# A change to a kernel

A Trainium2 kernel in raw Bass. Each change is traced through the code before it is run; then its result is given, and at the end why.

## The inputs

From the reference program:

~~~python
kernel_name = 'mk_gnn_resnorm_d1_gnn_r8_15c3ff'
~~~

The reference program's inputs, by name, type and shape:

~~~text
x: float32 [1250, 768]
src: int32 [41250]
dst: int32 [41250]
edge_weight1: float32 [41250, 1]
L0_gnn_W_ah: float32 [768, 768]
L0_gnn_b_ah: float32 [768]
L0_gnn_W0: float32 [768, 768]
L0_gnn_a_src0: float32 [4, 192]
L0_gnn_a_dst0: float32 [4, 192]
L0_gnn_b0: float32 [768]
L0_gnn_W1: float32 [768, 768]
L0_gnn_a_src1: float32 [4, 192]
L0_gnn_a_dst1: float32 [4, 192]
L0_gnn_b1: float32 [768]
L0_gnn_W2: float32 [768, 768]
L0_gnn_a_src2: float32 [4, 192]
L0_gnn_a_dst2: float32 [4, 192]
L0_gnn_b2: float32 [768]
L0_gnn_W_out: float32 [2304, 768]
L0_gnn_b_out: float32 [768]
~~~

## The kernel

This version passes the check below. Parts that the changes do not touch are left out, as marked.

~~~python
from contextlib import ExitStack
import concourse.bass as bass
from concourse import mybir
N, D = 1250, 768
LAYERS, HEADS = 3, 4
C = D // HEADS
EDGES = 41250
SLOPE = 0.2
EPS = 1e-05
PT = 125
NT = N // PT
KP = 128
KT = D // KP
LH = LAYERS * HEADS
WD = 12
NW = -(-N // WD)
NP = NW * WD
MC = NT * WD
UNITS = [(w, min(w + 2, NW)) for w in range(0, NW, 2)]
NU = len(UNITS)
BANKS = [(w, min(w + 4, NW)) for w in range(0, NW, 4)]
NG = len(BANKS)
CPW = 4
EPR = 2
SLOT = KP * CPW
# ... lines 26 to 28 left out
GE = 33
GP = EDGES // (PT * GE)
PASSES = -(-EDGES // MORE)
BLOCKS = CPW // EPR * 2
BATCHES = [(0, 4, 4), (4, 8, 12), (12, 20, 24), (24, 32, 40), (40, 52, 60), (60, 76, 84), (84, 96, NW)]
WIDEST = max(z - a for a, m, z in BATCHES)
ONES = 3
RING = 250
# ... lines 37 to 48 stand in the diff
HW = C + 1
PAIRS = LH // 2
DEFER = LH - 3
# ... lines 52 to 66 stand in the diff
HEAD_START = 3
SPLIT = range(8, 15)
FEAT = 6
# ... lines 70 to 72 left out
PK = 2 * C // KP
WO_ORDER = list(range(HI_FIRST)) + list(SPLIT) + [k for k in range(HI_FIRST, LAYERS * KT) if k not in SPLIT]
OK = LAYERS * KT
PSLOTS = 5
XSLOTS = 2
VSLOTS = 3
NOBODY = -3.0e38
ROWS16 = (slice(0, 112), slice(112, PT))
HUGE = 1.0e30
# ... lines 82 to 90 stand in the diff
    return min(2 * bank_of(b) + 3, NU - 1)
def in_block(d):
    return min(d // PT, NT - 1)
def batch_of(w):
    return [i for i, (a, z) in enumerate(BATCHES) if a <= w < z][0]
def gnn_program(nc, x, xT_rows, dst, edges, W_ah, b_ah, W_all, a_all, b_all, W_out, b_out, out):
# ... lines 97 to 100 left out
    h_dram = nc.dram_tensor("h_dram", (N, LH, C), f32).ap()
    as_dram = nc.dram_tensor("as_dram", (LH, N), f32).ap()
    u_dram = nc.dram_tensor("u_dram", (2 * LH, N), f32).ap()
    xs_dram = nc.dram_tensor("xs_dram", (NT, KP, OK, PT), f32).ap()
    with ExitStack() as ctx:
        def sb(name, shape, dt=f32):
# ... lines 107 to 113 left out
        R_CNT = region("R_CNT", 6304)
        R_W = region("R_W", 11440)
        R_X1 = region("R_X1", 7504)
        R_XIN = region("R_XIN", 7616)
        R_MASK = region("R_MASK", 6256)
        R_HOUT = region("R_HOUT", 2 * D)
        R_ROWS = region("R_ROWS", OK * D - 6256 - 2 * D)
        R_EXP = region("R_EXP", 5000)
        assert at["R_W"] == at["R_CNT"] + 4 * 6304
        assert at["R_ROWS"] == at["R_MASK"] + 4 * (6256 + 2 * D)
        def rounded(name, region, start, shape):
            return nc.alloc_sbuf_tensor_at(name, [128, *shape], f32r, offset=at[region] + 4 * start)
        def view(region, start, rows, shape, dt=f32):
            size = 1
            for s in shape:
                size *= s
            words = size * (2 if dt in (f16, bf16, u16) else 4) // 4
            v = region[0:rows, start:start + words]
            if dt != f32:
                v = v.bitcast(dt)
            names = "abcd"[:len(shape)]
            if len(shape) > 1:
                v = v.rearrange(f"p ({' '.join(names)}) -> p {' '.join(names)}",
                                **dict(zip(names[1:], shape[1:])))
            return v, start + words
        cntT, _ = view(R_CNT, 0, PT, (NT, NP), u16)
        mask, _ = view(R_MASK, 0, PT, (NT, N), bf16)
# ... lines 141 to 153 left out
        reach_g, o = view(R_CNT, o, PT, (2, NW, 2), f16)
        reach, o = view(R_CNT, o, PT, (2, NW))
# ... lines 156 to 176 stand in the diff
        keys, o = view(R_EXP, o, KP, (NW, BLOCKS * EPR), f16)
        cols, o = view(R_EXP, o, KP, (PT * EPR,), f16)
        win_at, o = view(R_EXP, o, KP, (NW,))
        Wa, o = view(R_EXP, o, KP, (2, C), bf16)
        key_e, o = view(R_EXP, o, KP, (2 * CPW * WIDEST,))
        key_room = (key_e, key_j, key_t)
        e8_more, o = view(R_EXP, o, KP, (1, MORE_CPW, 2), i32)
        keys_more, o = view(R_EXP, o, KP, (1, 2 * MORE_CPW), f16)
# ... lines 185 to 193 stand in the diff
        w_raw = [view(R_W, w_at[n][1], KP, (KT, w_wide[n]))[0][:, :, 0:HALF] for n in range(PARTS)]
        asB, o = view(R_ROWS, 0, KP, (2, N))
        masked, o = view(R_ROWS, o, PT, (2, N), bf16)
        z, o = view(R_ROWS, o, PT, (2, NT, LH))
# ... lines 198 to 204 stand in the diff
        expo, _ = view(R_EXP, o, PT, (XSLOTS, N))
        uB1, o = view(R_X1, 0, KP, (2, N))
        uB = [uB0, uB1]
        masked2, o = view(R_X1, o, PT, (LATE_ROOM, N), bf16)
        uT2, o = view(R_X1, o, 2 * LH, (N,))
        z2, o = view(R_X1, o, PT, (2, NT, LH))
        att, o = view(R_XIN, 0, PT, (NT, 2 * C))
        xsT, _ = view(R_XIN, o, KP, (PK, N))
        Wo_sb = nc.alloc_sbuf_tensor_at("Wo_sb", [128, OK, D], f32, offset=at["R_MASK"])[:]
        Wo_hi = rounded("Wo_hi", "R_CNT", 0, (OK, D))
        Wo_lo = rounded("Wo_lo", "R_MASK", 0, (OK, D))
        xs_first, _ = view(R_EXP, 0, KP, (OK, PT))
        xs_raw = [view(R_W, 7576, KP, (OK, PT))[0], view(R_X1, 0, KP, (OK, PT))[0]]
        xs_hi = [rounded("xs_hi0", "R_XIN", 0, (OK, PT)), rounded("xs_hi1", "R_X1", 2504, (OK, PT))]
        xs_lo = [rounded("xs_lo0", "R_XIN", 2256, (OK, PT)), rounded("xs_lo1", "R_X1", 4760, (OK, PT))]
        early = OK - PK
        xf_hi = rounded("xf_hi", "R_EXP", 2504, (len(SPLIT), PT))
        xf_lo = rounded("xf_lo", "R_EXP", SPLIT[0] * PT, (len(SPLIT), PT))
        xf_raw = xs_first[:, SPLIT[0]:SPLIT[-1] + 1]
        xres, _ = view(R_W, 9832, PT, (2, D))
        yt, o = view(R_EXP, 2504, PT, (2, D))
        boB, _ = view(R_EXP, o, PT, (D,))
        yo, _ = view(R_XIN, 4512, PT, (2, D))
        h_outs, _ = view(R_HOUT, 0, 128, (2, D))
        h_out = h_outs[0:PT]
        ident = sb("ident", [128, 128])
        ident16 = sb("ident16", [128, 128], f16)
# ... lines 232 to 238 stand in the diff
        def score_columns(n, w):
            return w[n][:, :, HALF:w_wide[n]].rearrange("p k (w h) -> p k w h", w=2)
        s08 = sb("s08", [PT, NT, LH])
        s02 = sb("s02", [PT, NT, LH])
        amax = sb("amax", [PT, NT, LH])
# ... lines 244 to 256 left out
        ps = ctx.enter_context(nc.psum_tensor("ps", [128, 8 * BANK], f32))
        bank = lambda b: ps[:, b * BANK:(b + 1) * BANK]
        def out_at(q, t):
            return t * 256 + (3 * BANK if q == 1 and t >= 4 else 0)
        OWN_FIRST = list(range(4, NT)) + list(range(4))
# ... lines 262 to 268 stand in the diff
            first_in late_hi late_lo bo_in wo_hi wo_used wo_lo xf_hi xf_lo xs_hi xs_lo res_used y_ps y_sum stat_done std_done yo_ready chain pchain amax_done""".split()
        S = {n: sem(n) for n in names}
        x0_in = [sem(f"x0_in{i}") for i in range(G0_PARTS)]
        x_in = [sem(f"x_in{g}") for g in range(len(GROUPS))]
        wah_in = [sem(f"wah_in{m}") for m in range(KT)]
# ... lines 274 to 281 left out
        a_in = [sem(f"a_in{l}") for l in range(LAYERS)]
        wv_in = [sem(f"wv_in{i}") for i in range(VSLOTS)]
# ... lines 284 to 291 left out
        def w_half(n):
            return W_all[n // 2].rearrange("(k p) f -> p k f", p=KP)[:, :, n % 2 * HALF:(n % 2 + 1) * HALF]
# ... lines 294 to 296 left out
        def load_slots(eng, kind, w0, w1, signal):
            for a in range(w0, w1, 4):
                z = min(a + 4, w1)
                _, places = nc.values_load_multi_w_load_instructions(
                    table[0:1, a:z], engines=[kind], min_val=0, max_val=EDGES,
                    skip_runtime_bounds_check_because="the table holds EDGES less GE times a count of groups, 0 to EDGES / GE")
                for w, place in zip(range(a, z), places):
                    eng.dma_start(e8[:, w:w + 1].rearrange("p o i s -> p (o i s)"),
                                  edges[ds(place, SLOT)].rearrange("(p i) s -> p (i s)", i=CPW)).then_inc(signal, 16)
        @block.sync
        def _(sp):
            sp.dma_start(e_int, dst.rearrange("o (p e) -> p (o e)", p=PT)).then_inc(S["edges_in"], 16)
# ... lines 309 to 317 stand in the diff
                if i >= VSLOTS:
                    sp.wait_ge(S["v_made"], 2 * HEADS * (i - VSLOTS + 1))
                sp.dma_start(Wv[:, i % VSLOTS], W_all[l, k * KP:(k + 1) * KP]).then_inc(wv_in[i % VSLOTS], 16)
            sp.wait_ge(x0_in[G0_PARTS - 2], 16)
            load_a(0)
            for k in range(V_HEAD):
                load_v(0, k)
# ... lines 325 to 340 stand in the diff
                    sp.wait_ge(S["more_read"], t * NW + w + 1)
                    start = sp.value_load(table[0:1, ds(w, 1)], min_val=0, max_val=EDGES)
                    sp.dma_start(e8_more[:, 0].rearrange("p i s -> p (i s)"),
                                 edges[ds(start + t * MORE + SLOT, MORE)].rearrange("(p i) s -> p (i s)", i=MORE_CPW)
# ... lines 345 to 351 stand in the diff
                    sp.wait_ge(S["max_made"], NT * (hh - 1))
# ... lines 353 to 367 stand in the diff
            sp.wait_ge(S["u_stored"], 16)
            uu = u_dram.rearrange("(w h) n -> h w n", w=2)
            def load_u(p, q):
                sp.dma_start(uB[q], uu[ds(2 * p + q, 1)].broadcast_to((KP, 2, N))).then_inc(uB_in[q], 16)
            def load_h(p, q):
                for rows in ROWS16:
                    sp.dma_start(hB[rows, q, :, 0:C].rearrange("n t (o c) -> n t o c", o=1),
# ... lines 375 to 384 left out
            sp.wait_ge(S["h_ps"], NT * PARTS)
            load_u(0, 1)
            sp.wait_ge(h_stored[0], 32 * (LAYERS * NT // 2 + 1))
            sp.wait_ge(h_stored[1], 32 * (LAYERS * NT // 2 + 1))
# ... lines 389 to 398 left out
            def store_u(nth, h0, h1):
                sp.wait_ge(S["uT_sb"], (nth + 1) * len(GROUPS))
# ... lines 401 to 409 left out
            sp.wait_ge(S["u_used"], LH - 1)
            sp.dma_start(xs_first[:, 0:early], xs_dram[0, :, 0:early]).then_inc(S["first_in"], 16)
            sp.wait_ge(S["u_used"], LH)
# ... lines 413 to 426 left out
            sp.wait_ge(S["p_used"], PSLOTS + LH * NT)
            for t in range(2):
                load_res(t)
            sp.dma_start(boB, b_out.broadcast_to((PT, D))).then_inc(S["bo_in"], 16)
# ... lines 431 to 442 left out
        def _(pool):
# ... lines 444 to 473 left out
            pool.wait_ge(S["h_ps"], NT * (PARTS - 1))
            nc.gpsimd.memset(hB[:, :, :, C:HW], 1.0).then_inc(S["hB_ones"], 1)
# ... lines 476 to 485 left out
            pool.wait_ge(S["max_made"], LH * NT)
# ... lines 487 to 491 left out
        def _(act):
            def load_w_ah(m):
                act.dma_start(W_ah_sb[m].rearrange("p k f -> p (k f)"), W_ah[m]).then_inc(wah_in[m], 16)
            def load_x(g):
                t0, w = GROUPS[g]
                act.dma_start(xT[g].rearrange("p k n -> p (k n)"),
                              xT_rows[:, KT * PT * t0:KT * PT * (t0 + w)]).then_inc(x_in[g], 16)
            load_w_ah(0)
            for i in range(G0_PARTS):
                kk = slice(KT // G0_PARTS * i, KT // G0_PARTS * (i + 1))
                wide = GROUPS[0][1] * PT
                act.dma_start(xT[0][:, kk].rearrange("p k n -> p (k n)"),
                              xT_rows[:, kk.start * wide:kk.stop * wide]).then_inc(x0_in[i], 16)
            load_w_ah(1)
            def counts_out(i):
                w0, w1 = BANKS[i]
                d0, d1 = WD * w0, min(WD * w1, N)
                act.wait_ge(S["win_done"], min(2 * i + 2, NU))
                acc = bank(i % 2)[0:PT, 0:(w1 - w0) * MC].rearrange("p (x j) -> p j x", j=NT)
                nc.scalar.copy(cntT[:, :, d0:WD * w1], acc).then_inc(S["acc_free"], 1)
# ... lines 512 to 514 left out
                for a, z in ((d0, min(d1, turn)), (turn, d1)):
                    if a < z:
                        ins = nc.scalar.activation(stage[:, :, a % RING:a % RING + z - a], acc[:, :, a - d0:z - d0],
                                                   ACT.Relu, bias=1.0, scale=-1.0)
                ins.then_inc(S["stage_sb"], 1)
            def mask_out(out, first, signal):
                flat = out.rearrange("p o n -> p (o n)")
                nc.scalar.activation(flat[:, 0:8 * PT].rearrange("p (b n) -> p b n", b=2),
                                     ps[0:PT, first * BANK:(first + 2) * BANK].rearrange("p (b n) -> p b n", b=2)[:, :, 0:4 * PT],
# ... lines 524 to 529 stand in the diff
                act.wait_ge(S["turn_ps"], i + 1)
                nc.scalar.activation(x1T[:, m, o:o + w], bank(5 + i % 3)[:, 0:w], ACT.Relu, bias=b_ah_sb[:, m:m + 1])
                nc.scalar.activation(x1_hi[:, m, o:o + w], bank(5 + i % 3)[:, 0:w], ACT.Relu, bias=b_ah_sb[:, m:m + 1]
                                     ).then_inc(S["turn_sb"], 1)
# ... lines 534 to 540 stand in the diff
            for i in range(1, X1_HEAD // KT):
                x1_out(i)
            for un in range(NU):
                if un % 2 or un == NU - 1:
# ... lines 545 to 551 left out
            x1_out(x1_upto(NU - 1) // KT)
            act.wait_ge(S["mask_mm"], NT)
            mask_out(mask[:, NT - 1:NT], 2, S["mask_ready"])
            def round_w(n):
# ... lines 556 to 569 stand in the diff
                act.wait_ge(S["consts_made"], 5)
                more, each = passes(act)
# ... lines 572 to 580 left out
            act.sem_inc(h_stored[1], 32)
            def shifts_out(first, place):
# ... lines 583 to 592 stand in the diff
                for t in range(NT):
                    i, slot = 5 * c + t // 2, (5 * c + t // 2) % 2
# ... lines 595 to 601 stand in the diff
                                   bank((2 * c + t) % 4)[0:PT, 0:HALF]).then_inc(S["h_sb"], 1)
                    if t % 2:
# ... lines 604 to 608 left out
                                          ).then_inc(h_stored[slot], 16)
                    if t == RAW_AT and 1 <= n < PARTS - 1:
# ... lines 611 to 630 stand in the diff
                n = 2 * NT * p + r
                act.wait_ge(S["x_ready"], n + 1)
# ... lines 633 to 638 left out
            for n in range(PARTS):
                h_part(n)
            def head_out(p, q):
# ... lines 642 to 644 left out
                for t in range(NT):
                    o = out_at(q, t)
                    nc.scalar.activation(att[:, t, q * C:(q + 1) * C], ps[0:PT, o:o + C], ACT.Copy,
                                         scale=rinv[:, q, t:t + 1]).then_inc(S["out_evac"], 1)
            def features(p, k):
                if k == 0:
                    act.wait_ge(S["xs_free"], p + 1)
                    nc.scalar.copy(b_pair[:], b_all_sb[:, ds(PK * p, PK)]).then_inc(S["b_pair_sb"], 1)
# ... lines 653 to 657 left out
            def pair(p, last, nth=None):
# ... lines 659 to 669 left out
                if last:
                    act.wait_ge(S["p_ready"], LH * NT)
# ... lines 672 to 677 left out
            def round_wo(k):
                nc.scalar.copy(Wo_hi[:, k], Wo_sb[:, k]).then_inc(S["wo_hi"], 1)
# ... lines 680 to 688 left out
            act.wait_ge(S["p_used"], PSLOTS + LH * NT)
            nc.scalar.copy(xf_hi[:], xf_raw).then_inc(S["xf_hi"], 1)
# ... lines 691 to 693 left out
            nc.scalar.copy(xs_hi[1][:, 0:early], xs_raw[1][:, 0:early]).then_inc(S["xs_hi"], 1)
            act.wait_ge(S["attT_sb"], 9 * PAIRS + 1)
            nc.scalar.copy(xs_hi[1][:, early:OK], xsT[:, :, PT:2 * PT]).then_inc(S["late_hi"], 1)
            for k in WO_ORDER[HI_FIRST + len(SPLIT):]:
                round_wo(k)
            for t in range(NT):
                if 2 <= t + 1 < NT:
# ... lines 701 to 704 left out
                    nc.scalar.copy(xs_hi[(t + 1) % 2][:], xs_raw[(t + 1) % 2]).then_inc(S["xs_hi"], 1)
# ... lines 706 to 708 left out
        def _(dve):
# ... lines 710 to 722 left out
            groups = e_f.rearrange("p (g e) -> p g e", e=GE)
# ... lines 724 to 740 left out
            nc.vector.tensor_scalar(table[0:1, 0:NW], bank(3)[0:1, 0:NW], -float(GE), float(EDGES), ALU.mult, ALU.add
                                    ).then_inc(S["table_sb"], 1)
            def reduce_v(l, k):
                i = KT * l + k
                if k == 0:
                    dve.wait_ge(a_in[l], 16)
                dve.wait_ge(wv_in[i % VSLOTS], 16 * (i // VSLOTS + 1))
                for w in range(2):
                    for h in range(HEADS):
                        m = 2 * HEADS * i + HEADS * w + h
                        col = w * LH + l * HEADS + h
# ... lines 752 to 758 stand in the diff
                wide = count * chunks
                e8f = room[0][:, 0:2 * wide].rearrange("p (w s i) -> p w s i", w=count, s=2)
# ... lines 761 to 783 left out
            for i, (w0, mid, w1) in enumerate(BATCHES):
# ... lines 785 to 788 left out
                for un in range(w0 // 2, -(-w1 // 2)):
                    wa, wz = UNITS[un]
                    if un >= ONES:
                        dve.wait_ge(S["win_done"], un - ONES + 1)
# ... lines 793 to 804 left out
            def more_counts():
# ... lines 806 to 809 left out
                with dve.Fori(0, more) as t:
                    with dve.Fori(0, each) as w:
# ... lines 812 to 823 left out
                        acc = bank(7)[0:PT, 256:256 + MC].rearrange("p (x j) -> p j x", j=NT)
                        step(nc.vector.tensor_tensor(part, acc, part, ALU.add))
                        for second in range(2):
                            dve.wait_ge(S["more_mm"], 2 * nth + second + 1)
                            nc.vector.tensor_scalar(stage_more, cntT[:, :, ds(block_of(dve, w, second) * PT, PT)], 0.0, None,
# ... lines 829 to 835 stand in the diff
                dve.wait_ge(S["w_hi"], n + 1)
                nc.vector.tensor_tensor(Wl_lo[n][:, :, 0:HALF], w_raw[n], Wl_hi[n][:, :, 0:HALF].bitcast(f32), ALU.subtract
                                        ).then_inc(S["w_lo"], 1)
            def rest_v(n):
# ... lines 840 to 863 stand in the diff
            def shifts(h0, h1, z):
                ad = asad[:, :, LH + h0:LH + h1]
# ... lines 866 to 871 left out
                link(nc.vector.tensor_tensor(u[:, :, h0:h1], ad, z0, ALU.subtract))
                link(nc.vector.tensor_tensor(u[:, :, LH + h0:LH + h1], z1, z0, ALU.subtract))
# ... lines 874 to 887 left out
            def weight_tile(p, r):
                p, r = p + r // (2 * NT), r % (2 * NT)
                dve.wait_ge(S["exp_done"], 2 * NT * p + r + XSLOTS + 1)
                nc.vector.scalar_tensor_tensor(out=prob[r % PSLOTS], in0=prob[r % PSLOTS], scalar=HUGE,
                                               in1=cntT[:, r % NT, 0:N], op0=ALU.min, op1=ALU.mult
                                               ).then_inc(S["p_ready"], 1)
            def invert(p, q):
                dve.wait_ge(S["p_used"], 2 * NT * p + NT * (q + 1) + PSLOTS)
                dve.wait_ge(S["out_evac"], NT * (2 * p + q + 1) + 1)
                for t0, t1 in ((0, 4), (4, NT)):
                    o = out_at(q, t0)
                    ins = nc.vector.tensor_scalar(rsum[:, q, t0:t1], ps[0:PT, o:o + (t1 - t0) * 256]
                                                  .rearrange("p (t w) -> p t w", w=256)[:, :, C], 1e-16, None, ALU.add)
                ins.then_inc(S["rsum_sb"], 1)
# ... lines 902 to 914 stand in the diff
                    nc.vector.tensor_tensor_reduce(out=masked[:, i % 2], in0=mask[:, b], in1=asB[0:PT, hh % 2], scale=1.0,
                                                   scalar=NOBODY, op0=ALU.add, op1=ALU.max,
                                                   accum_out=amax[:, b, hh:hh + 1]).then_inc(S["max_made"], 1)
                if hh == ROUND_A - 1:
                    for w in range(2):
                        link(nc.vector.memset(u[:, :, w * LH + ROUND_A:(w + 1) * LH], 0.0))
                    shifts(0, ROUND_A, z)
            def late_max(nth):
                hh, b = DEFER + nth // NT, nth % NT
                if b == 0:
                    dve.wait_ge(asB_in[hh % 2], 16 * (hh // 2 + 1))
                dve.wait_ge(S["max_made"], NT * DEFER + nth - LATE_ROOM + 1)
                nc.vector.tensor_tensor_reduce(out=masked2[:, nth % LATE_ROOM], in0=mask[:, b], in1=asB[0:PT, hh % 2], scale=1.0,
                                               scalar=NOBODY, op0=ALU.add, op1=ALU.max,
                                               accum_out=amax[:, b, hh:hh + 1]).then_inc(S["max_made"], 1)
            def pair(p, last):
                for r in range(EARLY + 1, (2 * NT if last else 2 * NT + EARLY + 1)):
# ... lines 932 to 936 left out
                    if p == 2 and r == ROUND_B_AT:
                        dve.wait_ge(S["uT_ps"], len(GROUPS))
                        shifts(ROUND_A, ROUND_B, z)
                    if p == PAIRS - 2 and r == ROUND_C_AT:
                        dve.wait_ge(S["uT_ps"], 2 * len(GROUPS))
# ... lines 942 to 950 left out
            dve.wait_ge(S["h_ps"], NT * PARTS)
# ... lines 952 to 955 left out
            def rest_wo(k):
                dve.wait_ge(S["wo_hi"], WO_ORDER.index(k) + 1)
# ... lines 958 to 968 left out
            nc.vector.tensor_tensor(xf_lo[:], xf_raw, xf_hi[:].bitcast(f32), ALU.subtract).then_inc(S["xf_lo"], 1)
# ... lines 970 to 972 left out
            nc.vector.tensor_tensor(xs_lo[1][:, 0:early], xs_raw[1][:, 0:early], xs_hi[1][:, 0:early].bitcast(f32),
                                    ALU.subtract).then_inc(S["xs_lo"], 1)
            dve.wait_ge(S["late_hi"], 1)
            nc.vector.tensor_tensor(xs_lo[1][:, early:OK], xsT[:, :, PT:2 * PT], xs_hi[1][:, early:OK].bitcast(f32),
                                    ALU.subtract).then_inc(S["late_lo"], 1)
# ... lines 978 to 1013 left out
        def _(pe):
            mm = nc.tensor.matmul
# ... lines 1016 to 1023 left out
            def unit(u):
# ... lines 1025 to 1031 left out
                if u % 2 or u == NU - 1:
# ... lines 1033 to 1036 left out
                    for a, z in zip(cuts, cuts[1:]):
                        ins = mm(own[:, a - d0:z - d0, a // PT], ident16[0:PT, 0:PT], ident16[0:PT, a % PT:a % PT + z - a],
                                 start=False, stop=(z == d1), skip_group_check=True)
                ins.then_inc(S["win_done"], 1)
            def mask_block(part, first, signal):
                for j in range(NT):
                    o = (first + j // 4) * BANK + j % 4 * PT
                    ins = mm(ps[0:PT, o:o + PT], part[:, j], ident16[0:PT, 0:PT], start=True, stop=True)
                ins.then_inc(signal, 1)
            def x1_step(s):
                i, k = s // KT, s % KT
                m, g = X1_ORDER[i]
                o, w = GROUPS[g][0] * PT, GROUPS[g][1] * PT
                if k == 0:
# ... lines 1051 to 1062 stand in the diff
                x1_step(s)
            pe.wait_ge(S["reach_sb"], 1)
            for w in range(2):
                ins = nc.tensor.transpose(bank(2)[0:NW, w * 128:w * 128 + PT], reach[:, w], ident[0:PT, 0:PT])
            ins.then_inc(S["reachT_ps"], 1)
            pe.wait_ge(S["ab_sb"], 1)
            mm(bank(3)[0:1, 0:NW], ab[:, 0:1], ident[0:NW, 0:NW], start=True, stop=True)
            mm(bank(3)[0:1, NW:2 * NW], ab[:, 2:3], ident[0:NW, 0:NW], start=True, stop=True).then_inc(S["rows_ps"], 1)
            for s in range(KT // G0_PARTS, X1_HEAD):
                x1_step(s)
            for un in range(NU):
# ... lines 1074 to 1090 left out
            TERMS = ((x1_hi, Wl_hi), (x1_hi, Wl_lo), (x1_lo, Wl_hi))
            def h_product(n, t, k, i, last):
                xx, ww = TERMS[i]
                return mm(bank((2 * (n % 2) + t) % 4)[0:PT, 0:w_wide[n]], xx[:, k, t * PT:(t + 1) * PT], ww[n][:, k],
                          start=(k == 0 and i == 0), stop=last, skip_group_check=True)
            def h_products(n, t, blocks):
                for k in blocks:
# ... lines 1098 to 1114 stand in the diff
                    pe.wait_ge(S["asad_sb"], NT * n + g + w)
                    for tt in range(w):
                        ins = nc.tensor.transpose(bank(5 + GROUPS.index((g, w)))[0:heads.stop - heads.start, tt * PT:(tt + 1) * PT],
                                                  asad[:, g + tt, heads], ident[0:PT, 0:PT])
                    ins.then_inc(S["asT_ps"], 1)
            def more_counts():
                pe.sem_inc(S["more_mm"], 1)
                more, each = passes(pe)
                pe.wait_ge(S["turn_sb"], x1_whole(KT - 1))
                pe.wait_ge(S["h_sb"], 3)
                with pe.Fori(0, more) as t:
                    with pe.Fori(0, each) as w:
                        nth = t * NW + w
                        pe.wait_ge(S["more_ones"], nth + 1)
                        edge_products(bank(7)[0:PT, 256:256 + MC], ones_more, MORE_CPW, True, True).then_inc(S["more_ps"], 1)
# ... lines 1130 to 1140 left out
            pe.wait_ge(S["stage_sb"], NG)
            def h_part(n):
# ... lines 1143 to 1156 stand in the diff
                    if n == 0 and t < 3:
# ... lines 1158 to 1165 stand in the diff
                        ins = h_products(n, t, range(KT // 2, KT))
                    else:
                        ins = h_products(n, t, range(KT))
# ... lines 1169 to 1176 stand in the diff
                pe.wait_ge(S["amax_done"], count)
                for i, (g, w) in enumerate(GROUPS):
                    for tt in range(w):
                        ins = nc.tensor.transpose(bank(5 + i)[0:2 * LH, tt * PT:(tt + 1) * PT], u[:, g + tt],
                                                  ident[0:PT, 0:PT])
                    ins.then_inc(S["uT_ps"], 1)
            for n in range(PARTS):
                h_part(n)
            pe.wait_ge(S["uT_sb"], len(GROUPS))
            pe.wait_ge(S["h_sb"], 4 + PARTS * NT)
# ... lines 1187 to 1224 left out
            def pair(p, last, nth=None):
                for r in range(FEAT, 2 * NT if last else 2 * NT + FEAT):
                    if nth is not None and r == NT:
                        pe.wait_ge(S["uT_sb"], (nth + 1) * len(GROUPS))
# ... lines 1229 to 1245 left out
            pe.wait_ge(S["out_evac"], NT * LH + 1)
            for k in range(OK):
# ... lines 1248 to 1252 left out
                if k in SPLIT:
                    pe.wait_ge(S["xf_lo"], 1)
                    pe.wait_ge(S["wo_lo"], WO_ORDER.index(k) + 1)
# ... lines 1256 to 1273 left out
            for t in range(1, NT):
# ... lines 1275 to 1279 left out
                if t < NT - 1:
                    for k in range(OK):
                        if t == 1:
                            pe.wait_ge(S["wo_lo"], WO_ORDER.index(k) + 1)
# ... lines 1284 to 1296 left out
_OUT = (N, D)
def kernel(**inputs):
# ... lines 1299 to 1305 left out
    xT = i["x"].T.reshape(KT, KP, N).transpose(1, 0, 2)
    xT = np.concatenate([xT[:, :, t * PT:(t + w) * PT].reshape(KP, KT * w * PT) for t, w in GROUPS], axis=1)
# ... lines 1308 to 1320 left out
    args = [nc.dram_tensor(k, v.shape, mybir.dt.from_np(v.dtype), kind="ExternalInput").ap()
            for k, v in arrays.items()]
    args.append(nc.dram_tensor("out_0", _OUT, mybir.dt.float32, kind="ExternalOutput").ap())
# ... lines 1324 to 1326 left out
~~~

## The check

Each version is built for the chip and then run in the instruction-level simulator with its race detector on. The run must end, and the outputs must be finite and agree with the reference within bounds. A version can fail by a data race, a semaphore race, a deadlock, NaN or inf, wrong values, a read of memory that it has not written, or a refusal by the build. The simulator fills memory that was never written with NaN and refuses most reads of bytes that still belong to an earlier tile.

## Change 1, to the kernel above

~~~diff
--- before.py
+++ after.py
@@ -37,12 +37,14 @@
 X1_HEAD = 12
 V_HEAD = 1
 V_TURN = 2
-V_AHEAD = V_TURN + 2
 G0_PARTS = 3
 BANK = 512
 COLS = [(c, min(BANK, N - c)) for c in range(0, N, BANK)]
 GROUPS = [(g, min(4, NT - g)) for g in range(0, NT, 4)]
-X1_ORDER = [(m, 0) for m in range(KT)] + [(m, g) for m in range(KT) for g in (1, 2)]
+X1_ORDER = [(m, g) for g in (0, 2, 1) for m in range(KT)]
+G_AT = {0: 0, 2: KT, 1: 2 * KT}
+SLOW = 36
+SLOW_AT = 31
 X1_STEPS = KT * len(X1_ORDER)
 HALF = D // 2
 LAST = ((0, BANK), (BANK, D))
@@ -52,15 +54,18 @@
 ROUND_B = 8 + 2
 ROUND_A = 8
 ROUND_B_AT = 3
-SCORED = [2 * ROUND_A, 2 * HEADS]
+SCORED = [2 * HEADS] * LAYERS
 REST_W_AT = {(0, NT - 1): 2, (3, 0): 3, (5, 0): 4, (7, 1): 5}
 LATE_ROOM = 5
 LATE_AT = (3, 4, 5, 13, 14, 15, 16)
 LATE_IN = (7, 7, 7, 7, 2)
 ROUND_C_AT = 5
 PARTS = 2 * LAYERS
-W0_AT = 15
-V_LAST_AT = 7
+W0_AT = 16
+V0_AT = 15
+XG_AT = (6, 7)
+WG_AT = (8, 9)
+V_NEXT_AT = (8, 3)
 ROUND_AT = 5
 RAW_AT = 1
 HI_FIRST = 3
@@ -82,9 +87,9 @@
 MORE_STEPS = 6
 MAGIC = 12582912.0
 def x1_upto(u):
-    return X1_HEAD + 3 * (u + 1) // 4
+    return min(X1_HEAD + 3 * (u + 1) // 4, SLOW) + max(0, u - SLOW_AT)
 def x1_whole(m):
-    return KT + 2 * m + 2
+    return G_AT[1] + m + 1
 def bank_of(b):
     return -(-PT * (b + 1) // (4 * WD)) - 1
 def block_after(b):
@@ -156,21 +161,30 @@
         x1T, _ = view(R_X1, 0, KP, (KT, N))
         x1_lo = rounded("x1_lo", "R_X1", 0, (KT, N))
         x1_hi = rounded("x1_hi", "R_XIN", 0, (KT, N))
-        xT, o = [], 4
+        xT, o = [], 0
         for g0, w in GROUPS:
             v, o = view(R_W, o, KP, (KT, w * PT))
             xT.append(v)
-        W_ah_sb = []
+        W_ah_sb, W_ah_at = [], []
+        o += 4
         for m in range(KT - 1):
+            if m == 3:
+                key_t, o = view(R_W, o, KP, (CPW * WIDEST,))
+            W_ah_at.append(("R_W", o))
             v, o = view(R_W, o, KP, (KT, KP))
             W_ah_sb.append(v)
-        key_t, o = view(R_W, o, KP, (CPW * WIDEST,))
         stage, o = view(R_ROWS, 0, PT, (NT, RING), f16)
+        o += 6
         Wv, o = view(R_ROWS, o, KP, (VSLOTS, D))
         aB0, o = view(R_ROWS, o, KP, (2, D))
-        aB = [aB0, view(R_HOUT, 0, KP, (2, D))[0]]
+        W_ah_at.append(("R_ROWS", o))
         v, o = view(R_ROWS, o, KP, (KT, KP))
         W_ah_sb.append(v)
+        wide1 = GROUPS[1][1] * PT
+        xg_hi = rounded("xg_hi", "R_W", 0, (KT, wide1))
+        xg_lo = rounded("xg_lo", "R_W", KT * wide1, (KT, wide1))
+        wg_hi = [rounded(f"wg_hi{i}", "R_HOUT", D * i, (KT, KP)) for i in range(2)]
+        wg_lo = [rounded(f"wg_lo{m}", *W_ah_at[m], (KT, KP)) for m in range(KT)]
         key_j, o = view(R_ROWS, o, KP, (CPW * WIDEST,))
         ones, o = view(R_EXP, 0, KP, (ONES, 2 * BLOCKS * PT * EPR), f16)
         e8, o = view(R_EXP, o, KP, (NW, CPW, 2), i32)
@@ -185,9 +199,9 @@
         key_more, o = view(R_EXP, o, KP, (4 * MORE_CPW,))
         key_room_more = (key_more[:, 0:2 * MORE_CPW], key_more[:, 2 * MORE_CPW:3 * MORE_CPW], key_more[:, 3 * MORE_CPW:])
         ones_more, _ = view(R_W, 0, KP, (2 * MORE_CPW * PT,), f16)
-        asT, _ = view(R_ROWS, 2 * N, ROUND_A, (N,))
+        asT, _ = view(R_EXP, 3000, HEADS, (N,))
         w_at = [(0, 7504), (4864, 2504), (0, 7504), (4808, 2504), (0, 7504), (4808, 2504)]
-        w_wide = [HALF + v for v in SCORED] + [HALF] * (PARTS - 2)
+        w_wide = [HALF + v for v in SCORED] + [HALF] * (PARTS - LAYERS)
         Wl_hi = [rounded("Wl_hi0", "R_EXP", 0, (KT, w_wide[0]))]
         Wl_hi += [rounded(f"Wl_hi{n}", "R_W", w_at[n][0], (KT, w_wide[n])) for n in range(1, PARTS)]
         Wl_lo = [rounded(f"Wl_lo{n}", "R_W", w_at[n][1], (KT, w_wide[n])) for n in range(PARTS)]
@@ -198,7 +212,6 @@
         o += NT * PT // 2
         stage_more, _ = view(R_EXP, KT * w_wide[0] + 4, PT, (NT, PT), f16)
         uT, _ = view(R_ROWS, o, 2 * LH, (N,))
-        asT_last, _ = view(R_ROWS, o, HEADS, (N,))
         prob = [view(R_W, N * i, PT, (N,))[0] for i in range(PSLOTS)]
         hB, _ = view(R_W, 7576, PT, (2, NT, HW))
         uB0, o = view(R_EXP, 0, KP, (2, N))
@@ -232,7 +245,7 @@
         u_place = sb("u_place", [128, NT * 2 * LH])
         u = u_place[0:PT].rearrange("p (t h) -> p t h", t=NT)
         V = u_place[:, 0:KT * 2 * LH].rearrange("p (k h) -> p k h", k=KT)
-        heads_of = [slice(0, ROUND_A), slice(ROUND_A, LH)]
+        heads_of = [slice(HEADS * l, HEADS * (l + 1)) for l in range(LAYERS)]
         V_part = [V.rearrange("p k (w h) -> p k w h", w=2)[:, :, :, h] for h in heads_of]
         asad = sb("asad", [PT, NT, 2 * LH])
         asad_part = [asad[:].rearrange("p t (w h) -> p t w h", w=2)[:, :, :, h] for h in heads_of]
@@ -262,7 +275,7 @@
         names = """edges_in small_in consts_made edges_f reach_sb reachT_ps ab_sb rows_ps table_sb
             turn_ps turn_sb ones_ready win_done acc_free stage_sb mask_mm mask_ready
             more_in more_chain more_read more_ones more_ps more_stage more_mm more_mask
-            v_made v_hi v_lo x1_lo asad_sb asT_ps asT_sb as_stored
+            xg_hi xg_lo wg_hi wg_lo v_made v_hi v_lo x1_lo asad_sb asT_ps asT_sb as_stored
             max_made scores_ready b_pair_sb uT_ps uT_sb u_stored
             w_in_first w_in w_hi w_lo h_ps h_sb x_ready exp_done p_ready p_used hB_ones
             rsum_sb rinv_sb out_evac attT_ps attT_sb xs_stored xs_free u_used wo_in
@@ -309,9 +322,9 @@
             sp.dma_start(b_ah_sb[:], b_ah).then_inc(S["small_in"], 16)
             sp.dma_start(b_all_sb[:], b_all).then_inc(S["small_in"], 16)
             def load_a(l):
-                if l >= 2:
-                    sp.wait_ge(S["v_made"], 2 * HEADS * KT * (l - 1))
-                sp.dma_start(aB[l % 2].rearrange("p w f -> p (w f)"),
+                if l >= 1:
+                    sp.wait_ge(S["v_made"], 2 * HEADS * KT * l)
+                sp.dma_start(aB0.rearrange("p w f -> p (w f)"),
                              a_all[l:l + 1].rearrange("l w f -> l (w f)").broadcast_to((KP, 2 * D))).then_inc(a_in[l], 16)
             def load_v(l, k):
                 i = KT * l + k
@@ -325,16 +338,14 @@
             sp.wait_ge(S["table_sb"], 1)
             for i, (w0, mid, w1) in enumerate(BATCHES):
                 load_slots(sp, mybir.EngineType.SP, w0, mid, win_in[i])
-            for l in range(LAYERS):
-                for k in range(V_HEAD if l == 0 else 0, V_AHEAD if l == 2 else KT):
-                    load_v(l, k)
-                    if (l, k) == (0, VSLOTS):
-                        load_a(1)
-                    if (l, k) == (1, VSLOTS):
-                        load_a(2)
-                    if (l, k) == (2, 0):
-                        sp.wait_ge(S["turn_ps"], x1_whole(3))
-                        sp.dma_start(w_raw[0], w_half(0)).then_inc(S["w_in_first"], 16)
+            for k in range(V_HEAD, KT):
+                load_v(0, k)
+            for k in range(V_TURN):
+                load_v(1, k)
+            sp.wait_ge(S["turn_ps"], x1_whole(2))
+            sp.dma_start(w_raw[0], w_half(0)).then_inc(S["w_in_first"], 16)
+            load_a(1)
+            load_v(1, V_TURN)
             more, each = passes(sp)
             with sp.Fori(0, more) as t:
                 with sp.Fori(0, each) as w:
@@ -345,7 +356,12 @@
                                  ).then_inc(S["more_in"], 16)
             sp.wait_ge(S["turn_ps"], x1_whole(KT - 1))
             sp.dma_start(w_raw[1], w_half(1)).then_inc(S["w_in"], 16)
-            for k in range(V_AHEAD, KT):
+            for k in range(V_TURN + 1, KT):
+                load_v(1, k)
+            for k in range(VSLOTS - 1):
+                load_v(2, k)
+            load_a(2)
+            for k in range(VSLOTS - 1, KT):
                 load_v(2, k)
             def load_as(hh):
                 if hh >= 2:
@@ -353,15 +369,18 @@
                 sp.dma_start(asB[:, hh % 2], as_dram[hh:hh + 1].broadcast_to((KP, N))).then_inc(asB_in[hh % 2], 16)
             last = GROUPS[-1][0] * PT
             sp.wait_ge(S["asT_sb"], len(GROUPS) - 1)
-            sp.dma_start(as_dram[0:ROUND_A, 0:last], asT[:, 0:last]).then_inc(S["as_stored"], 16)
+            sp.dma_start(as_dram[0:HEADS, 0:last], asT[:, 0:last]).then_inc(S["as_stored"], 16)
             sp.wait_ge(S["asT_sb"], len(GROUPS))
-            sp.dma_start(as_dram[0:ROUND_A, last:N], asT[:, last:N]).then_inc(S["as_stored"], 16)
+            sp.dma_start(as_dram[0:HEADS, last:N], asT[:, last:N]).then_inc(S["as_stored"], 16)
             sp.wait_ge(S["as_stored"], 32)
             for hh in range(DEFER):
-                if hh == ROUND_A:
-                    sp.wait_ge(S["asT_sb"], 2 * len(GROUPS))
-                    sp.dma_start(as_dram[ROUND_A:LH], asT_last).then_inc(S["as_stored"], 16)
-                    sp.wait_ge(S["as_stored"], 48)
+                if hh >= HEADS and hh % HEADS == 0:
+                    l = hh // HEADS
+                    sp.wait_ge(S["asT_sb"], (l + 1) * len(GROUPS))
+                    sp.dma_start(as_dram[hh:hh + HEADS], asT).then_inc(S["as_stored"], 16)
+                    sp.wait_ge(S["as_stored"], 16 * (l + 2))
+                if hh == 1:
+                    sp.wait_ge(S["v_made"], 2 * HEADS * KT * LAYERS)
                 load_as(hh)
             sp.wait_ge(S["uT_sb"], len(GROUPS))
             sp.dma_start(u_dram, uT).then_inc(S["u_stored"], 16)
@@ -524,6 +543,9 @@
                                      ACT.Copy, scale=NOBODY).then_inc(signal, 1)
                 nc.scalar.activation(flat[:, 8 * PT:N], bank(first + 2)[0:PT, 0:2 * PT], ACT.Copy, scale=NOBODY
                                      ).then_inc(signal, 1)
+            def round_wah(m):
+                act.wait_ge(wah_in[m], 16)
+                nc.scalar.copy(wg_hi[m % 2][:], W_ah_sb[m]).then_inc(S["wg_hi"], 1)
             def x1_out(i):
                 m, g = X1_ORDER[i]
                 o, w = GROUPS[g][0] * PT, GROUPS[g][1] * PT
@@ -534,7 +556,15 @@
                 if i + 2 < KT:
                     load_w_ah(i + 2)
                 elif i + 2 - KT < len(GROUPS) - 1:
-                    load_x(i + 3 - KT)
+                    load_x(len(GROUPS) - 1 - (i + 2 - KT))
+                if i in XG_AT:
+                    kk = slice(KT // 2 * XG_AT.index(i), KT // 2 * (XG_AT.index(i) + 1))
+                    act.wait_ge(x_in[1], 16)
+                    nc.scalar.copy(xg_hi[:, kk], xT[1][:, kk]).then_inc(S["xg_hi"], 1)
+                if i in WG_AT:
+                    round_wah(WG_AT.index(i))
+                if G_AT[1] <= i < G_AT[1] + KT - 2:
+                    round_wah(i - G_AT[1] + 2)
             act.wait_ge(S["small_in"], 32)
             x1_out(0)
             act.wait_ge(S["table_sb"], 1)
@@ -556,14 +586,15 @@
                 act.wait_ge(S["w_in"] if n else S["w_in_first"], 16 * max(n, 1))
                 nc.scalar.copy(Wl_hi[n][:, :, 0:HALF], w_raw[n]).then_inc(S["w_hi"], 1)
             def round_v(n):
-                act.wait_ge(S["v_made"], 2 * HEADS * KT * (2 + n))
+                act.wait_ge(S["v_made"], 2 * HEADS * KT * (n + 1))
                 nc.scalar.copy(score_columns(n, Wl_hi), V_part[n]).then_inc(S["v_hi"], 1)
             for i in range(x1_upto(NU - 1) // KT + 1, len(X1_ORDER)):
                 x1_out(i)
+                if i == V0_AT:
+                    act.wait_ge(S["win_done"], NU)
+                    round_v(0)
                 if i == W0_AT:
-                    act.wait_ge(S["win_done"], NU)
                     round_w(0)
-                    round_v(0)
             act.sem_inc(S["exp_done"], XSLOTS)
             def more_masks():
                 act.sem_inc(S["more_mask"], 1)
@@ -583,10 +614,10 @@
                 for i, (g, w) in enumerate(GROUPS):
                     act.wait_ge(S["uT_ps"], first + i + 1)
                     nc.scalar.copy(place[:, g * PT:(g + w) * PT], bank(5 + i)[0:2 * LH, 0:w * PT]).then_inc(S["uT_sb"], 1)
-            def source_rows(out, first, groups):
+            def source_rows(first, groups):
                 for i, (g, w) in enumerate(groups):
                     act.wait_ge(S["asT_ps"], first + i + 1)
-                    nc.scalar.copy(out[:, g * PT:(g + w) * PT], bank(5 + GROUPS.index((g, w)))[0:out.shape[0], 0:w * PT]
+                    nc.scalar.copy(asT[:, g * PT:(g + w) * PT], bank(5 + GROUPS.index((g, w)))[0:HEADS, 0:w * PT]
                                    ).then_inc(S["asT_sb"], 1)
             def h_part(n):
                 l, c = n // 2, n % 2
@@ -595,7 +626,7 @@
                     act.wait_ge(S["h_ps"], NT * n + t + 1)
                     if t % 2 == 0:
                         act.wait_ge(h_stored[slot], 32 * (NT // 2 * l + i // 2 + 1))
-                    if n < 2:
+                    if n < LAYERS:
                         nc.scalar.copy(asad_part[n][:, t], bank((2 * c + t) % 4)[0:PT, HALF:w_wide[n]]
                                        .rearrange("p (w h) -> p w h", w=2)).then_inc(S["asad_sb"], 1)
                     nc.scalar.copy(h_out[:, slot, t % 2 * HALF:(t % 2 + 1) * HALF],
@@ -611,20 +642,20 @@
                         act.dma_start(w_raw[n + 1], w_half(n + 1)).then_inc(S["w_in"], 16)
                     if t == ROUND_AT and n < PARTS - 1:
                         round_w(n + 1)
-                    if n == 0 and t == V_LAST_AT:
-                        round_v(1)
+                    if n < LAYERS - 1 and t == V_NEXT_AT[n]:
+                        round_v(n + 1)
                     if n == 0 and t == NT - 2:
-                        source_rows(asT, 0, GROUPS[:-1])
+                        source_rows(0, GROUPS[:-1])
                     if n == 0 and t == NT - 1:
-                        source_rows(asT, len(GROUPS) - 1, GROUPS[-1:])
-                    if n == 2 and t == 0:
-                        source_rows(asT_last, len(GROUPS), GROUPS)
+                        source_rows(len(GROUPS) - 1, GROUPS[-1:])
+                    if 2 <= n <= LAYERS and t == 0:
+                        act.wait_ge(S["as_stored"], 16 * n)
+                        source_rows(len(GROUPS) * (n - 1), GROUPS)
                     if n == 0 and t == 0:
                         more_masks()
                     if n == PARTS - 1 and t - EXP_AT in (0, 1):
                         exp_tile(0, t - EXP_AT)
                     if t == U_AT and n == PARTS - 1:
-                        act.wait_ge(S["as_stored"], 48)
                         shifts_out(0, uT)
             def exp_tile(p, r):
                 p, r = p + r // (2 * NT), r % (2 * NT)
@@ -752,7 +783,7 @@
                         if m >= 2:
                             dve.wait_ge(S["v_made"], m - 1)
                         nc.vector.tensor_tensor_reduce(out=Wa[:, m % 2], in0=Wv[:, i % VSLOTS, h * C:(h + 1) * C],
-                                                       in1=aB[l % 2][:, w, h * C:(h + 1) * C], scale=1.0, scalar=0.0,
+                                                       in1=aB0[:, w, h * C:(h + 1) * C], scale=1.0, scalar=0.0,
                                                        op0=ALU.mult, op1=ALU.add, accum_out=V[:, k, col:col + 1]
                                                        ).then_inc(S["v_made"], 1)
             def key_columns(raw, out, first, count, chunks, room, link):
@@ -829,7 +860,7 @@
                                                     ALU.is_equal).then_inc(S["more_stage"], 1)
             def rest_x1(g, m0, m1):
                 o, w = GROUPS[g][0] * PT, GROUPS[g][1] * PT
-                dve.wait_ge(S["turn_sb"], m1 if g == 0 else KT + 2 * (m1 - 1) + g)
+                dve.wait_ge(S["turn_sb"], G_AT[g] + m1)
                 nc.vector.tensor_tensor(x1_lo[:, m0:m1, o:o + w], x1T[:, m0:m1, o:o + w],
                                         x1_hi[:, m0:m1, o:o + w].bitcast(f32), ALU.subtract).then_inc(S["x1_lo"], 1)
             def rest_w(n):
@@ -840,24 +871,35 @@
                 dve.wait_ge(S["v_hi"], n + 1)
                 nc.vector.tensor_tensor(score_columns(n, Wl_lo), V_part[n], score_columns(n, Wl_hi).bitcast(f32), ALU.subtract
                                         ).then_inc(S["v_lo"], 1)
-            for l in range(2):
-                for k in range(V_HEAD if l == 0 else 0, KT):
-                    reduce_v(l, k)
+            def rest_wah(m):
+                dve.wait_ge(S["wg_hi"], m + 1)
+                dve.wait_ge(S["turn_ps"], G_AT[2] + m + 1)
+                nc.vector.tensor_tensor(wg_lo[m][:], W_ah_sb[m], wg_hi[m % 2][:].bitcast(f32), ALU.subtract
+                                        ).then_inc(S["wg_lo"], 1)
+            dve.wait_ge(S["xg_hi"], 2)
+            nc.vector.tensor_tensor(xg_lo[:], xT[1], xg_hi[:].bitcast(f32), ALU.subtract).then_inc(S["xg_lo"], 1)
+            rest_wah(0)
+            for k in range(V_HEAD, KT):
+                reduce_v(0, k)
+                rest_wah(k)
             rest_x1(0, 0, KT)
             for k in range(V_TURN - 1):
-                reduce_v(2, k)
+                reduce_v(1, k)
+            rest_v(0)
             rest_w(0)
-            rest_v(0)
-            reduce_v(2, V_TURN - 1)
+            reduce_v(1, V_TURN - 1)
+            dve.wait_ge(S["turn_ps"], x1_whole(KT - 1))
             more_counts()
             rest_x1(1, 0, KT)
             rest_x1(2, 0, KT)
             for k in range(V_TURN, KT):
-                reduce_v(2, k)
+                reduce_v(1, k)
             rest_w(1)
             rest_v(1)
+            for k in range(KT):
+                reduce_v(2, k)
             def slopes():
-                dve.wait_ge(S["asad_sb"], 2 * NT)
+                dve.wait_ge(S["asad_sb"], LAYERS * NT)
                 nc.vector.tensor_scalar(s08[:], asad[:, :, 0:LH], 1.0 - SLOPE, None, ALU.mult)
                 link(nc.vector.tensor_scalar(s02[:], asad[:, :, 0:LH], SLOPE, None, ALU.mult))
                 dve.sem_inc(S["scores_ready"], 1)
@@ -902,13 +944,16 @@
                 dve.wait_ge(S["rsum_sb"], 2 * p + q + 1)
                 nc.vector.reciprocal(rinv[:, q], rsum[:, q]).then_inc(S["rinv_sb"], 1)
             dve.wait_ge(S["mask_ready"], 2 * NT + 1)
+            dve.wait_ge(S["v_made"], 2 * HEADS * KT * LAYERS)
             for hh in range(DEFER):
                 dve.wait_ge(asB_in[hh % 2], 16 * (hh // 2 + 1))
                 for b in range(NT):
                     i = NT * hh + b
                     if (hh, b) in REST_W_AT:
                         rest_w(REST_W_AT[hh, b])
-                    if (hh, b) == (4, 0):
+                        if REST_W_AT[hh, b] < LAYERS:
+                            rest_v(REST_W_AT[hh, b])
+                    if (hh, b) == (6, 0):
                         slopes()
                     if i >= 2:
                         dve.wait_ge(S["max_made"], i - 1)
@@ -1051,12 +1096,19 @@
                     if i >= 3:
                         pe.wait_ge(S["turn_sb"], i - 2)
                     pe.wait_ge(wah_in[m], 16)
-                    if g > 0:
+                    if g == 2:
                         pe.wait_ge(x_in[g], 16)
+                    if g == 1:
+                        pe.wait_ge(S["xg_lo"], 1)
+                        pe.wait_ge(S["wg_lo"], m + 1)
                 if i == 0 and k % (KT // G0_PARTS) == 0:
                     pe.wait_ge(x0_in[k // (KT // G0_PARTS)], 16)
-                ins = mm(bank(5 + i % 3)[:, 0:w], W_ah_sb[m][:, k], xT[g][:, k],
-                         start=(k == 0), stop=(k == KT - 1))
+                out = bank(5 + i % 3)[:, 0:w]
+                if g != 1:
+                    ins = mm(out, W_ah_sb[m][:, k], xT[g][:, k], start=(k == 0), stop=(k == KT - 1))
+                else:
+                    for n, (ww, xx) in enumerate(((wg_hi[m % 2], xg_hi), (wg_hi[m % 2], xg_lo), (wg_lo[m], xg_hi))):
+                        ins = mm(out, ww[:, k], xx[:, k], start=(k == 0 and n == 0), stop=(k == KT - 1 and n == 2))
                 if k == KT - 1:
                     ins.then_inc(S["turn_ps"], 1)
             for s in range(KT // G0_PARTS):
@@ -1098,17 +1150,17 @@
                     for i in range(3):
                         ins = h_product(n, t, k, i, k == blocks[-1] and i == 2)
                 return ins
-            def hi_terms(t):
-                for i in range(2):
-                    if i == 1:
-                        pe.wait_ge(S["w_lo"], 1)
-                        pe.wait_ge(S["v_lo"], 1)
-                    for k in range(KT):
-                        h_product(0, t, k, i, False)
-            def lo_terms(t):
-                pe.wait_ge(S["x1_lo"], 1 + (t >= 4) + (t >= 8))
+            def terms(t, i, last=False):
+                if i == 0:
+                    pe.wait_ge(S["w_hi"], 1)
+                    pe.wait_ge(S["v_hi"], 1)
+                if i == 1:
+                    pe.wait_ge(S["w_lo"], 1)
+                    pe.wait_ge(S["v_lo"], 1)
+                if i == 2:
+                    pe.wait_ge(S["x1_lo"], 1 + (t >= 4) + (t >= 8))
                 for k in range(KT):
-                    ins = h_product(0, t, k, 2, k == KT - 1)
+                    ins = h_product(0, t, k, i, last and k == KT - 1)
                 return ins
             def source_turn(n, heads, groups):
                 for g, w in groups:
@@ -1143,14 +1195,16 @@
                 pe.wait_ge(S["w_hi"], n + 1)
                 if n == 0:
                     pe.wait_ge(S["v_hi"], 1)
-                    hi_terms(0)
-                    hi_terms(3)
-                    lo_terms(0).then_inc(S["h_ps"], 1)
+                    terms(0, 0)
+                    terms(3, 0)
+                    terms(0, 2)
+                    terms(0, 1, True).then_inc(S["h_ps"], 1)
+                    terms(3, 1)
                     more_counts()
                 else:
                     pe.wait_ge(S["w_lo"], n + 1)
-                if n == 1:
-                    pe.wait_ge(S["v_lo"], 2)
+                if 1 <= n < LAYERS:
+                    pe.wait_ge(S["v_lo"], n + 1)
                 for t in range(1 if n == 0 else 0, NT):
                     if n > 0 or t > 3:
                         pe.wait_ge(S["h_sb"], NT * n + t + 1)
@@ -1158,8 +1212,9 @@
                         ins = h_products(n, t, range(KT - t, KT))
                     elif n == 0:
                         if t > 3:
-                            hi_terms(t)
-                        ins = lo_terms(t)
+                            terms(t, 0)
+                            terms(t, 1)
+                        ins = terms(t, 2, True)
                     elif n == 1 and t == 0:
                         h_products(n, t, range(KT // 2))
                         source_turn(0, heads_of[0], GROUPS[-1:])
@@ -1169,8 +1224,8 @@
                     ins.then_inc(S["h_ps"], 1)
                     if n == 0 and t == NT - 2:
                         source_turn(0, heads_of[0], GROUPS[:-1])
-                    if n == 2 and t == 0:
-                        source_turn(1, heads_of[1], GROUPS)
+                    if 2 <= n <= LAYERS and t == 0:
+                        source_turn(n - 1, heads_of[n - 1], GROUPS)
                     if t == U_AT and n == PARTS - 1:
                         shifts(1)
             def shifts(count):
~~~

### Trace

1. Hunks in order.
- Constants: `X1_ORDER` becomes g = 0, 2, 1, with `G_AT`; `x1_upto` and `x1_whole` change; `SCORED` is 8 for three parts; `W0_AT` 16, `V0_AT` 15, `V_NEXT_AT` (8, 3).
- Layout: xT starts at 0, key_t moves between W_ah 2 and 3, one aB0, new xg_hi/xg_lo/wg_hi/wg_lo; asT moves to R_EXP 3000 with 4 rows, asT_last goes.
- `heads_of`: three slices. Names: four new semaphores.
- SP: order of load_a, load_v, w_raw; three rounds of as stores.
- ACT: round_wah, the xg_hi copies, load_x reversed, round_v per layer, source_rows per layer; the `as_stored` 48 wait before shifts_out goes.
- DVE: rest_wah, xg_lo, reduce_v order, a turn_ps wait before more_counts, slopes at (6, 0).
- PE: group 1 as three f32r products; terms() replaces hi_terms/lo_terms; source_turn at n = 2 and 3.

2. Space, in words. R_W: xT 0, 3000, 6000 to 7500; plus 4; W_ah 0-2 at 7504, 8272, 9040; key_t 9808-9904 (WIDEST = 24); W_ah 3 and 4 at 9904 and 10672, ending at 11440, the region's size. R_ROWS: stage to 1250, Wv 1256-3560, aB0 to 5096, W_ah 5 to 5864, key_j to 5960, under 6032. R_HOUT: two wg_hi of 768 fill 1536. It all fits.

3. Loads. i=4 gives `load_x(2)`, i=5 `load_x(1)`. PE needs `x_in[2]` from i=6, so the order suits. x1_upto(31)=36 and x1_upto(52)=36+21=57, monotone, so the units stop inside i=9, still group 2. ACT then takes x1_out(9) and the rest from 10. Group 1 starts at i=12, after DVE's batches. The ACT unit-loop lines and PE mask order are left out; nothing is inferred from them.

4. xg buffers. Does xg_hi (0-3000) overwrite xT[0] while PE reads it? ACT copies after x1_out(6), which waits `turn_ps` 7, past i=5. xg_lo lies on xT[1] at 3000 exactly; DVE waits `xg_hi` 2, both ACT reads done, and writes each element where it read it. PE waits `xg_lo` 1. No g=1 product reads xT[1] any more.

5. wg buffers. round_wah(0), (1) run at i=8, 9; round_wah(2..5) at i=12..15. wg_hi[0] is rewritten for m=2 after turn_ps 13, when PE is done with m=0, and PE had waited `wg_lo` 1, so DVE's read is over too. m=4 is written after turn_ps 15, likewise. wg_lo[m] overwrites W_ah_sb[m]: `dve.wait_ge(S["turn_ps"], G_AT[2] + m + 1)` is past PE's g=2 read and `wg_hi` m+1 is past ACT's. Is there a cycle? rest_wah(5) needs ACT at i=15, PE i=15 needs `wg_lo` 4, and DVE gave that two turns earlier. reduce_v(0,5) precedes rest_wah(5), and its data come before SP's first turn wait. Closed. Matmul operands are both f32r in SBUF, [128,128] by [128,500], into one bank with 500 columns. That is legal.

6. w_raw[0] at 7504, last run ending at 9464+384=9848: over wg_lo 0-2 and part of key_t. SP waits turn_ps 15, when i=14 (m=2, g=1) is done. W_ah 3 starts at 9904, outside. key_t's last DVE use feeds ones that PE consumed in the units. rest_v(0) now comes before rest_w(0), writing score columns of the same rows; the DMA writes only 0:384 of each 392. Its `v_hi` 1 comes from ACT after turn_ps 16. Closed.

7. Single aB0. load_a(1) waits v_made 48, load_a(2) 96; load_v(1,0), (1,1) wait 32, 40; (2,0), (2,1) wait 80, 88. DVE: reduce_v(0,*) reaches 48, then (1,0), (1,1) to 64, more_counts, (1,2..5) to 96. SP's (1,2) needs 48, and (1,3) needs turn_ps 18 and 56. DVE's waits before its (1,2) include turn_ps 18, which PE reaches alone after wg_lo 6. No cycle.

8. ones_more at R_W 0 now shares with xg_hi until i=17. DVE's added `turn_ps` x1_whole(5)=18 covers it. w_raw[1] at 2504 waits for the same 18. Wl_hi[2], now 2352 wide, ends below 2504; Wl_lo[2] ends at 9856 and is staged after part 0 at n=1.

9. Part 0 on PE. t=0: i=0 with start, i=2, i=1 with stop; each kind appears once. t=3: i=0, i=1, then i=2 with stop. t≥4 reads x1_hi in `terms(t, 0)` before waiting x1_lo; is group 1 of x1_hi ready? `pe.wait_ge(S["turn_sb"], x1_whole(KT - 1))` in more_counts is 18, ahead of it. The first blocks for t=1, 2 are in lines left out. x1_lo order is groups 0, 1, 2 with waits 6, 18, 12; PE wants 1, 2, 3. Agreed.

10. round_v(1) at n=0 t=8 needs 96; DVE gets there before rest_w(1), which needs w_hi 2 from n=0 t=5. round_v(2) at n=1 t=3 needs 144, produced after rest_v(1). rest_v(2) runs at (0, 9), needing v_hi 3 and w_hi 3 from n=1 t=3 and 5. asB 0 for DVE's hh=0 needs source turns 0, finished at PE n=1 t=0, with v_lo 2 already given. No cycle.

11. asT, R_EXP 3000-4250, 4 rows. Underneath lie e8 (3000-3840) and keys (3840-4260), dead by n=0 t=8; Wl_hi[0] ends at 2352, stage_more at 2356+625=2981. Rewrites: n=2 waits as_stored 32, n=3 waits 48. SP issues the third store at hh=4, after load_as(3), which needs only max_made 20; DVE needs no ACT work beyond n=1 for that. The fourth needs asT_sb 9 from n=3. DVE's rest_w(3) at (3,0) needs n=2 t=5, rest_w(4) at (5,0) needs n=3 t=5: both reachable.

12. Does expo (2500-5000) overwrite asT before its last store? SP waits as_stored 64 before load_as(8), and load_u follows that in SP order. exp_tile waits `x_ready`, whose scores come from uB; the producer's lines are left out, but the uB load is behind that wait. The removed 48 wait guarded asT_last under uT; asT is no longer there.

13. R_ROWS reuse: asB slot 0 is 0-1250, short of Wv at 1256. Slot 1 covers Wv; SP at `hh == 1` waits v_made 144. masked and z cover Wv and aB0; DVE waits 144 too. uT (4615-5865) is written at n=5, long after wg_lo[5].

14. PSUM: source_turn(1) at n=2 waits asad_sb 14 or more, issued by ACT after its n=0 reads of banks 5-7; source_turn(2) waits 24, after ACT's n=2 t=0 reads. slopes waits 30 at (6,0), and the first shifts come after hh=7. u overlays V: the memset at hh=7 comes after v_hi 3 and DVE's rest_v(2).

15. No fault stands. The riskiest new access is the in-place wg_lo[m] over W_ah_sb[m], closed by the turn_ps and wg_hi waits of rest_wah; next is asT under expo, closed by as_stored 64 ahead of load_u. The expectation is a pass, with residual doubt in lines left out.

Verdict before the run: it passes the check (chance of passing: 82 in 100).

### Result

The version passed the check. It also gave the right result on a Trainium2 chip.

## Why change 1 passed

A near version failed with a data race:

~~~text
RaceCondition: Single-core race (core 0)
WRITE(R_ROWS) without proper synchronization with prior op READ(R_ROWS) which is DVE instruction #427, but this WRITE is only synchronized with DVE instructions through #426.
Prior Instruction I-3573 : DVE TENSOR_TENSOR_REDUCE wait:S[v_made]>=141 out=[dt.bfloat16@R_EXP_set+8980:[[10000, 128], [1, 192]], dt.float32@u_place_set+142:[[240, 128], [1, 1]]] in=[dt.float32@R_ROWS_set+3176:[[6032, 128], [1, 192]], dt.float32@R_ROWS_set+4712:[[6032, 128], [1, 192]], 0, 1] isa_opcode=174 verify=True op_name=TENSOR_TENSOR_REDUCE rd1_en=True subdim=0 shape=CustomDveShape.TTSS imm2=0.0 row=1 perf_max=0 stateful=False 
[cut]
~~~

From that version to this one:

~~~diff
--- before.py
+++ after.py
@@ -66,5 +66,5 @@
 XG_AT = (6, 7)
 WG_AT = (8, 9)
-V_NEXT_AT = 8
+V_NEXT_AT = (8, 3)
 ROUND_AT = 5
 RAW_AT = 1
@@ -643,5 +643,5 @@
                     if t == ROUND_AT and n < PARTS - 1:
                         round_w(n + 1)
-                    if n < LAYERS - 1 and t == V_NEXT_AT:
+                    if n < LAYERS - 1 and t == V_NEXT_AT[n]:
                         round_v(n + 1)
                     if n == 0 and t == NT - 2:
@@ -945,4 +945,5 @@
                 nc.vector.reciprocal(rinv[:, q], rsum[:, q]).then_inc(S["rinv_sb"], 1)
             dve.wait_ge(S["mask_ready"], 2 * NT + 1)
+            dve.wait_ge(S["v_made"], 2 * HEADS * KT * LAYERS)
             for hh in range(DEFER):
                 dve.wait_ge(asB_in[hh % 2], 16 * (hh // 2 + 1))
~~~

The tightest place is the reuse of R_ROWS after the last V reductions. `reduce_v(2, 5)` reads Wv slot 2 (words 2792 to 3560) and aB0. `masked` occupies 2500 to 3750, with slot 1 at 3125 to 3750. The message's prior read is m = 142: it waits `v_made` 141 and reads from 3176 (2792 + 384) and 4712.

Inside `reduce_v` the last wait, at m = 143, is 142, which covers completions only through m = 141. That matches "#426" against "#427". The unnamed WRITE is likely the second masked reduction (i = 1, slot 1), which has no `max_made` wait.

The added `dve.wait_ge(S["v_made"], 2 * HEADS * KT * LAYERS)` waits for 144, so every reduction has completed first. The `V_NEXT_AT` edit does not order this pair: `rest_v(2)` comes at (0, 9), after the write.

In the kernel before change 1, `rest_v(1)` followed `reduce_v(2, k)`. It waited for `v_hi` 2, which ACT gave only after `v_made` 144. Change 1 puts the layer 2 reductions last and loses that cover.

Rule: queue order on VectorE does not mean completion; a wait that covers the earlier instruction, or an explicit drain, is needed. The message shows the checker requires it for this write after read; the skill page measures only same-engine read-after-write.

The trace in hindsight. Step 13 decided it: it put `masked` over Wv and aB0 and closed it with "DVE waits 144 too". It did not work out that the reductions' own last wait is only 142, and step 15 ranked other accesses as riskiest. The result settles, for the simulator, the doubts of steps 9 and 12, which rest partly on left-out lines (the t = 1, 2 blocks, and the producer of `x_ready`), and step 3's left-out PE unit loop.

To carry over. When a change moves an engine's last reads of a scratch region to just before the same engine reuses it, check that a semaphore wait covers the final one or two instructions, since a wait in a block that formerly followed may have supplied it.
